# A change to a kernel

A Trainium2 kernel in raw Bass. Each change is traced through the code before it is run; then its result is given, and at the end why.

## The inputs

From the reference program:

~~~python
kernel_name = 'mk_gnn_preln_d2_gnn_r64_d02b62'
~~~

The reference program's inputs, by name, type and shape:

~~~text
x: float32 [50000, 128]
src: int32 [25000]
dst: int32 [25000]
edge_attr_128: float32 [25000, 128]
L0_gnn_W_pre: float32 [128, 256]
L0_gnn_b_pre: float32 [128]
L0_gnn_W_post: float32 [128, 1664]
L0_gnn_b_post: float32 [128]
L0_gnn_W_lin: float32 [128, 128]
L0_gnn_b_lin: float32 [128]
L1_gnn_W1: float32 [256, 256]
L1_gnn_b1: float32 [256]
L1_gnn_W2: float32 [256, 128]
L1_gnn_b2: float32 [128]
~~~

## The kernel

This version passes the check below. Parts that the changes do not touch are left out, as marked.

~~~python
import math
import concourse.bass as bass
from concourse import mybir
ALU = mybir.AluOpType
ACT = mybir.ActivationFunctionType
F32 = mybir.dt.float32
BF16 = mybir.dt.bfloat16
F32R = mybir.dt.float32r
I32 = mybir.dt.int32
P = 128
TILES = 4
CHUNK = P * TILES
# ... lines 13 to 16 left out
AGGS = 4
SCALERS = 3
MX, MN, ME, SD = range(AGGS)
def build(nc, x, src, dst, edge_attr, w_pre, b_pre, w_post, b_post, w_lin, b_lin, w1, b1, w2, b2, out):
# ... lines 21 to 23 left out
    assert F == P and HID == 2 * P and N >= CHUNK and N < FAR
    NODE_CHUNKS = -(-N // CHUNK)
    EDGE_CHUNKS = -(-E // CHUNK)
# ... lines 27 to 30 left out
    assert ROWS <= P and 5 * ROWS <= CHUNK and FULL_ROWS == ROWS - 1 and REST > 0
    LAST_EDGE_ROWS = E - (EDGE_CHUNKS - 1) * CHUNK
# ... lines 33 to 38 left out
    def sb(name, shape, dt=F32):
        return nc.alloc_sbuf_tensor(name, shape, dt)
    bank = [nc.alloc_psum_tensor(f"bank{i}", [P, CHUNK], F32) for i in range(8)]
    comb_blocks = [((b - 1) // AGGS, (b - 1) % AGGS, bank[1 + b // 4][:, b % 4 * P:(b % 4 + 1) * P])
                   for b in range(1, 1 + AGGS * SCALERS)]
    sems = {}
    def sem(name):
        if name not in sems:
            sems[name] = nc.alloc_semaphore(name)
        return sems[name]
    ident = sb("ident", [P, P])
    w_pre_sb = sb("w_pre_sb", [P, 2 * P])
# ... lines 51 to 61 stand in the diff
    comb_lo = sb("comb_lo", [P, AGGS - 1, SCALERS, P], F32R)
    comb_sd = sb("comb_sd", [P, SCALERS, P])
    w1_hi = sb("w1_hi", [P, HID], F32R)
    w1_lo = sb("w1_lo", [P, HID], F32R)
    w2_sb = sb("w2_sb", [P, 2, P])
    w1_attr = sb("w1_attr", [P, HID])
    b1_col = sb("b1_col", [P, 2])
    b_pre_col = sb("b_pre_col", [P, 1])
    b_post_col = sb("b_post_col", [P, 1])
    b_post_wide = sb("b_post_wide", [P, P])
# ... lines 72 to 75 left out
    lone_std = sb("lone_std", [P, SCALERS, P])
# ... lines 77 to 79 left out
    b2_hi = sb("b2_hi", [PAIR, CHUNK], F32R)
    b2_rows = sb("b2_rows", [PAIR, CHUNK], F32R)
    attr_mean = sb("attr_mean", [P, 2, CHUNK])
# ... lines 83 to 86 left out
    runs = sb("runs", [P, 5, 2, CHUNK])
# ... lines 88 to 112 left out
    nh2t = sb("nh2t", [P, 2, CHUNK], F32R)
    nut = sb("nut", [P, 2, 2, CHUNK])
    nh2l = sb("nh2l", [P, 2, CHUNK], F32R)
# ... lines 116 to 127 left out
    w_post_sb = hs[:].rearrange("p s j f -> p (s j f)")[:, 0:13 * P]
    rows = sb("rows", [P, 4, TILES, 2 * P])
    nh, nx = rows[:, :, :, 0:P], rows[:, :, :, P:2 * P]
# ... lines 131 to 133 left out
    keep = sb("keep", [P, 4, CHUNK], BF16)
    reset = sb("reset", [P, 4, CHUNK], BF16)
    lift = sb("lift", [P, 4, CHUNK], BF16)
    inv = sb("inv", [P, 4, CHUNK])
    idx = sb("idx", [P, 4, 2, TILES], I32)
    stats_go = sb("stats_go", [P, 1])
    gather_go = sb("gather_go", [P, 1])
    oidx = sb("oidx", [P, 4, TILES], I32)
    amp_att = sb("amp_att", [P, 4, 2, TILES])
    hst = sb("hst", [P, 2, CHUNK])
    nht = hst
    hdt = sb("hdt", [P, 2, CHUNK], F32R)
    hdl = sb("hdl", [P, 2, CHUNK], F32R)
    bsq = sb("bsq", [P, 2, CHUNK])
    run_max, run_min, run_sum, run_sq, run_attr = (runs[:, q] for q in range(5))
    w1_sb = run_attr.rearrange("p b (k h) -> p (b k) h", h=HID)[:, 0:2, :]
# ... lines 150 to 156 stand in the diff
    part = sb("part", [P, 2, P])
    part2 = sb("part2", [P, 2, P])
    x1 = nx1
    h2 = nh2
    h2t = nh2t
    h2l = nh2l
    ut = nut
    eout = nout
    bn2 = sb("bn2", [P, 2, TILES, 6])
    mv2 = sb("mv2", [P, 2, TILES, 2])
# ... lines 167 to 169 left out
    NU, EU = 4, 4
# ... lines 171 to 196 left out
    def node_rows(ap, c, i):
        base = min(c * CHUNK, N - CHUNK) + i * (NU * CHUNK)
        return ap[bass.ds(base, CHUNK), :].rearrange("(p j) f -> p j f", j=TILES)
    with nc.Block() as block:
        @block.sync
        def _(sp):
# ... lines 203 to 215 left out
            sp.dma_start(w_pre_sb[:], w_pre).then_inc(w, 16)
            sp.dma_start(w_post_sb, w_post).then_inc(w, 16)
# ... lines 218 to 222 left out
            with nc.allow_non_contiguous_dma(reason="a bias as one value per partition"):
                sp.dma_start(b1_col[:], b1.rearrange("(k p) -> p k", p=P)).then_inc(w, 16)
                sp.dma_start(b_pre_col[:], b_pre.rearrange("(p a) -> p a", a=1)).then_inc(w, 16)
                sp.dma_start(b_post_col[:], b_post.rearrange("(p a) -> p a", a=1)).then_inc(w, 16)
            r = sem("rows_out")
            def node_step(k, i):
# ... lines 229 to 242 left out
                if node(c):
# ... lines 244 to 248 left out
                    sp.dma_start(node_rows(table, c, i), rows[:, c % 4]).then_inc(sem(f"n_tabled{c % 4}"), 16)
# ... lines 250 to 255 left out
            def edge_step(k, i):
                c = k + 4
                if edge(c):
# ... lines 259 to 264 left out
                    for dst_sb, row in ((keep, keep_row), (reset, reset_row), (lift, lift_row), (inv, inv_row)):
                        sp.dma_start(dst_sb[:, s, :],
                                     row[bass.ds(c * CHUNK + i * (EU * CHUNK), CHUNK)]
                                     .rearrange("(a w) -> a w", a=1).to_broadcast([P, CHUNK])).then_inc(m, 16)
                c = k + 2
                if edge(c):
# ... lines 271 to 274 left out
                    if c < EDGE_CHUNKS - 1:
                        rows = edge_attr[bass.ds(c * CHUNK + i * (EU * CHUNK), CHUNK), :]
                        sp.dma_start(attr[:, s], rows.rearrange("(j p) f -> p j f", p=P)).then_inc(a, 16)
                    else:
                        full = LAST_EDGE_ROWS // P
                        base = c * CHUNK
# ... lines 281 to 286 left out
        def _(pool):
            fixed = sem("ident_ready")
            pool.memset(ident[:], 0.0).then_inc(sem("ident_zero"), 1)
            pool.iota(pos_i, pattern=[[1, RW]], base=1, channel_multiplier=RW).then_inc(sem("pos_ready"), 1)
            pool.wait_ge(sem("ident_zero"), 1)
            pool.affine_select(out=ident[:], in_=ident[:], compare_op=ALU.not_equal, fill=1.0, base=0,
                               pattern=[[-1, P]], channel_multiplier=1).then_inc(sem("ident_ready"), 1)
            pool.wait_ge(sem("const_ready"), 2)
            def node_step(k, i):
                c = k
                if node(c):
# ... lines 298 to 301 left out
                        pool.wait_ge(sem("weights_in"), 16 * 13)
                    pool.tensor_tensor(nx1b[:, c % 4], nx1[:, c % 2], b2_all[:], ALU.add).then_inc(sem("n_x1b"), 1)
                c = k + 2
                if node(c):
                    pool.wait_ge(sem(f"n_in{c % 4}"), 16 * (c // 4 + 1) + 16 * i)
                    if c >= 2:
                        pool.wait_ge(sem("n_x1"), c - 1 + NU * i)
                    pool.wait_ge(sem("n_rs1"), c + 1 + NU * i)
                    pool.tensor_tensor(nxc[:, c % 2], nx[:, c % 4], lone_const[:], ALU.add).then_inc(sem("n_xc"), 1)
                    for j in (2, 3):
# ... lines 312 to 322 stand in the diff
                if edge(c):
                    pool.wait_ge(sem(f"e_gathered{c % 4}"), 16 * 2 * TILES * (c // 4 + 1) + 16 * 2 * TILES * i)
                    if c == 0:
                        pool.wait_ge(sem("n_x1"), NODE_CHUNKS)
                    if c >= 2:
                        pool.wait_ge(sem("e_mixed"), TILES * (c - 1) + TILES * EU * i)
                    pool.tensor_tensor(xdc[:, c % 2], xd[:, c % 4], edge_const[:], ALU.add).then_inc(sem("e_xdc"), 1)
# ... lines 330 to 337 stand in the diff
                    pool.wait_ge(sem("e_out"), c + 1 + EU * i)
                    if c == 0:
                        for n in range(2):
                            pool.wait_ge(sem(f"n_stored{n}"), 16 * ((NODE_CHUNKS - n + 1) // 2))
                    if c >= 4:
                        pool.wait_ge(sem(f"e_scattered{c % 4}"), 16 * TILES * (c // 4) + 16 * TILES * i)
                    t = bass.ds(2 * c + (2 * EU) * i, 2)
                    pool.tensor_copy(oidx[:, c % 4].rearrange("p (r h) -> p r h", h=2), index[:, 2, t, :]).then_inc(sem("e_oidx"), 1)
                c = k + 4
                if edge(c):
# ... lines 348 to 358 left out
                        pool.wait_ge(sem("e_turned_d"), c - 3 + EU * i)
                        pool.wait_ge(sem("e_xdc"), c - 3 + EU * i)
                    t = bass.ds(2 * c + (2 * EU) * i, 2)
                    pool.tensor_copy(idx[:, s].rearrange("p w (r h) -> p w r h", h=2), index[:, 0:2, t, :]).then_inc(sem("e_idx"), 1)
                    pool.wait_ge(sem("e_idx"), c + 1 + EU * i)
                    if edge(k - 2):
                        pool.wait_ge(sem("e_oidx"), k - 1 + EU * i)
                    pool.tensor_tensor(gather_go[:], eps_col[:], eps_col[:], ALU.add)
                    g = sem(f"e_gathered{s}")
                    for j in range(TILES):
                        for which, to, of in ((0, hs, table_halves), (1, rows, table)):
                            pool.indirect_dma_start(
                                out=to[:, s, j, :], out_offset=None, in_=of,
# ... lines 372 to 379 stand in the diff
                        pool.wait_ge(sem("e_oidx"), k - 1)
                    for j in range(TILES):
                        pool.indirect_dma_start(
                            out=out, out_offset=bass.IndirectOffsetOnAxis(ap=oidx[:, c % 4, j:j + 1], axis=0),
                            in_=eout[:, c % 2, j, :], in_offset=None,
                            bounds_check=N - 1, oob_is_err=False).then_inc(sem(f"e_scattered{c % 4}"), 16)
                c = k
                if edge(c):
                    pool.wait_ge(sem("e_attr_run"), c + 1 + EU * i)
                    if c >= 2:
                        pool.wait_ge(sem("e_u_psum"), 2 * (c - 1) + 2 * EU * i)
                    if c < 4:
                        pool.wait_ge(sem(f"e_masks_in{c % 4}"), 64)
                    pool.tensor_tensor(attr_mean[:, c % 2, :], run_attr[:, c % 2, :], inv[:, c % 4, :],
                                       ALU.mult).then_inc(sem("e_attr_mean"), 1)
            run_passes(pool, node_step, edge_step)
            for s in range(4):
                pool.wait_ge(sem(f"e_scattered{s}"), 16 * TILES * ((EDGE_CHUNKS - s + 3) // 4))
        @block.tensor
        def _(pe):
# ... lines 400 to 406 stand in the diff
            pe.wait_ge(sem("row_carry_ready"), 1)
            pe.transpose(bank[6][0:ROWS, 0:1], row_carry[0:1, 0:ROWS], ident[0:1, 0:1]).then_inc(sem("carry_psum"), 1)
            pe.wait_ge(sem("weights_copied"), 1)
            for b in range(13):
# ... lines 411 to 416 stand in the diff
                pe.wait_ge(sem("to_turn_ready"), n + 1)
                for h, to in ((0, bank[0]), (1, bank[7])):
# ... lines 419 to 424 stand in the diff
            for s in range(SCALERS):
# ... lines 426 to 431 stand in the diff
                    pe.wait_ge(sem("n_norm1"), c + 1 + NU * i)
                    pe.wait_ge(sem("n_norm1_act"), c + 1 + NU * i)
                    pe.wait_ge(sem("n_norm1_pool"), c + 1 + NU * i)
                    if c >= 1:
                        pe.wait_ge(sem("n_ht"), c + NU * i)
                    for j in range(TILES):
                        mm = pe.transpose(bank[0][:, j * P:(j + 1) * P], nh[:, c % 4, j, :], ident[:])
                    mm.then_inc(sem("n_turn1"), 1)
                c = k - 1
                if node(c):
# ... lines 442 to 444 left out
                    for j in range(TILES):
                        mm = pe.transpose(bank[2][:, j * P:(j + 1) * P], nh2[:, c % 2, j, :], ident[:])
                    mm.then_inc(sem("n_turn2"), 1)
                c = k - 3
                if node(c):
# ... lines 450 to 452 left out
                    for j in range(TILES):
                        for m in range(2):
                            mm = pe.matmul(bank[5][:, j * P:(j + 1) * P], nut[:, c % 2, m, j * P:(j + 1) * P], w2_sb[:, m, :],
                                           start=(m == 0), stop=(m == 1))
                    mm.then_inc(sem("n_out_psum"), 1)
                c = k + 1
                if node(c):
# ... lines 460 to 462 left out
                    for j in range(TILES):
                        mm = pe.matmul(bank[1][:, j * P:(j + 1) * P], nht[:, c % 2, j * P:(j + 1) * P], comb_x[:],
                                       start=True, stop=True)
                    mm.then_inc(sem("n_y_psum"), 1)
                c = k - 2
                if node(c):
                    pe.wait_ge(sem("n_h2l"), c + 1 + NU * i)
                    for m in range(2):
                        if c >= 1:
                            pe.wait_ge(sem("n_ut"), 2 * c - 1 + m + 2 * NU * i)
                        cols = slice(m * P, (m + 1) * P)
                        pe.matmul(bank[6 + m][:], w1_lo[:, cols], nh2t[:, c % 2, :], start=True, stop=False)
                        pe.matmul(bank[6 + m][:], w1_hi[:, cols], nh2t[:, c % 2, :], start=False, stop=False)
                        pe.matmul(bank[6 + m][:], w1_hi[:, cols], nh2l[:, c % 2, :], start=False, stop=True).then_inc(sem("n_u_psum"), 1)
            def layer0(c, j, i):
                acc = bank[5 + j % 2]
# ... lines 479 to 486 left out
                cols = slice(j * P, (j + 1) * P)
                for a in (MX, MN, ME):
                    hi, lo = agg_hi[:, c % 2, a, cols], agg_lo[:, c % 2, a, cols]
                    w_hi, w_lo = (w[:, a].rearrange("p s f -> p (s f)") for w in (comb_hi, comb_lo))
                    if j == 0:
                        pe.wait_ge(sem(f"e_hi{a}"), c + 1 + EU * i)
                    pe.matmul(acc[:, 0:SCALERS * P], hi, w_lo, start=(a == MX), stop=False, skip_group_check=True)
                    pe.matmul(acc[:, 0:SCALERS * P], hi, w_hi, start=False, stop=False, skip_group_check=True)
                    if j == 0:
                        pe.wait_ge(sem(f"e_lo{a}"), c + 1 + EU * i)
                    pe.matmul(acc[:, 0:SCALERS * P], lo, w_hi, start=False, stop=False, skip_group_check=True)
                if j == 0:
# ... lines 499 to 507 stand in the diff
                if edge(c):
                    pe.wait_ge(sem(f"e_gathered{c % 4}"), 16 * 2 * TILES * (c // 4 + 1) + 16 * 2 * TILES * i)
                    if c == 0:
                        pe.wait_ge(sem("n_ht"), NODE_CHUNKS)
                        pe.wait_ge(sem("n_x1"), NODE_CHUNKS)
                    if c >= 3:
                        pe.wait_ge(sem("e_h2l"), c - 2 + EU * i)
# ... lines 515 to 520 stand in the diff
                        mm = pe.transpose(bank[1][:, j * P:(j + 1) * P], hd[:, c % 4, j, :], ident[:])
                    mm.then_inc(sem("e_turned_d"), 1)
                c = k
                if edge(c):
                    pe.wait_ge(sem(f"e_attr_in{c % 2}"),
                               16 * (c // 2 + 1) + 8 * EU * i + (16 if c == EDGE_CHUNKS - 1 else 0))
                    if c == 0:
                        pe.wait_ge(sem("n_h2l"), NODE_CHUNKS)
                    if c >= 1:
                        pe.wait_ge(sem("e_attr_run"), c + EU * i)
# ... lines 531 to 551 stand in the diff
                c = k - 1
                if edge(c):
                    pe.wait_ge(sem("e_norm2"), c + 1 + EU * i)
                    if not edge(k + 1) and c >= 1:
                        pe.wait_ge(sem("e_h2l"), c + EU * i)
                    for j in range(TILES):
                        mm = pe.transpose(bank[0][:, j * P:(j + 1) * P], h2[:, c % 2, j, :], ident[:])
                    mm.then_inc(sem("e_turned2"), 1)
                c = k
                if edge(c):
                    layer0(c, 2, i)
                c = k - 1
                if edge(c):
# ... lines 565 to 568 left out
                    for m, b in ((0, 7), (1, 1)):
                        if c >= 1:
                            pe.wait_ge(sem("e_ut"), 2 * c - 1 + m + 2 * EU * i)
                        cols = slice(m * P, (m + 1) * P)
                        pe.matmul(bank[b][:], w1_attr[:, cols], attr_mean[:, c % 2, :], start=True, stop=False)
                        pe.matmul(bank[b][:], w1_lo[:, cols], h2t[:, c % 2, :], start=False, stop=False)
                        pe.matmul(bank[b][:], w1_hi[:, cols], h2t[:, c % 2, :], start=False, stop=False)
                        if m == 0:
                            pe.wait_ge(sem("e_h2l"), c + 1 + EU * i)
                        pe.matmul(bank[b][:], w1_hi[:, cols], h2l[:, c % 2, :], start=False,
# ... lines 579 to 583 left out
                if edge(c):
                    pe.wait_ge(sem("e_ut"), 2 * (c + 1) + 2 * EU * i)
                    pe.matmul(bank[7][:], ones[:], b2_rows[:], start=True, stop=False, skip_group_check=True)
                    for j in range(TILES):
                        for m in range(2):
                            mm = pe.matmul(bank[7][:, j * P:(j + 1) * P], ut[:, c % 2, m, j * P:(j + 1) * P], w2_sb[:, m, :],
                                           start=False, stop=(m == 1), skip_group_check=True)
                    mm.then_inc(sem("e_out_psum"), 1)
            run_passes(pe, node_step, edge_step)
        @block.scalar
        def _(act):
            act.wait_ge(sem("count_ready"), 1)
            act.activation(to_turn[0:ROWS, 3, :], count[0:ROWS, :], ACT.Ln, bias=1.0).then_inc(sem("amp_ready"), 1)
            act.wait_ge(sem("eps_ready"), 1)
            act.wait_ge(sem("comb_ready"), 1)
            act.activation(comb_x[:], bank[1][:, 0:P], ACT.Copy)
            for s, a, block_psum in comb_blocks:
                to = comb_sd[:, s, :] if a == SD else comb_hi[:, a, s, :]
                last = act.activation(to, block_psum, ACT.Copy)
            last.then_inc(sem("comb_copied"), 1)
            def node_step(k, i):
                c = k
                if node(c):
# ... lines 607 to 609 left out
                    act.activation(nsd2[:, c % 2, :], nmv2[:, c % 2, :, 1], ACT.Sqrt, bias=eps_col[:]).then_inc(sem("n_sd2"), 1)
# ... lines 611 to 623 left out
                if node(c):
# ... lines 625 to 627 left out
                    act.activation(nsd1[:, c % 2, :], nmv1[:, c % 4, :, 1], ACT.Sqrt, bias=eps_col[:]).then_inc(sem("n_sd1"), 1)
                c = k
                if node(c):
# ... lines 631 to 634 left out
                    for j in range(TILES):
                        last = act.activation(nh2[:, b, j, :], nx1[:, b, j, :], ACT.Identity,
                                              scale=nrs2[:, b, j:j + 1], bias=nms2[:, b, j:j + 1])
                    last.then_inc(sem("n_norm2"), 1)
                c = k + 2
                if node(c):
                    act.wait_ge(sem("n_ms1"), c + 1 + NU * i)
                    act.activation(nh[:, c % 4, 1, :], nx[:, c % 4, 1, :], ACT.Identity,
                                   scale=nrs1[:, c % 4, 1:2], bias=nms1[:, c % 4, :]).then_inc(sem("n_norm1_act"), 1)
                c = k - 2
                if node(c):
                    for m in range(2):
# ... lines 647 to 649 left out
                        act.activation(nut[:, c % 2, m, :], bank[6 + m][:], ACT.Relu, bias=b1_col[:, m:m + 1]).then_inc(sem("n_ut"), 1)
            def edge_step(k, i):
                c = k - 1
                if edge(c):
# ... lines 654 to 656 left out
                    act.activation(sd2[:, c % 2, :], mv2[:, c % 2, :, 1], ACT.Sqrt, bias=eps_col[:]).then_inc(sem("e_sd2"), 1)
                c = k + 1
                if edge(c):
# ... lines 660 to 665 left out
                    act.wait_ge(sem("e_turned_d"), c + 1 + EU * i)
                    if c >= 2:
                        act.wait_ge(sem("e_layer0"), TILES * (c - 1) + TILES * EU * i)
                    act.activation(hdt[:, c % 2, :], bank[1][:], ACT.Relu).then_inc(sem("e_hdt"), 1)
                c = k - 1
                if edge(c):
                    b = c % 2
                    act.wait_ge(sem("e_ms2"), c + 1 + EU * i)
                    if c >= 2:
                        act.wait_ge(sem("e_turned2"), c - 1 + EU * i)
                    for j in range(TILES):
                        last = act.activation(h2[:, b, j, :], x1[:, b, j, :], ACT.Identity,
                                              scale=rs2[:, b, j:j + 1], bias=ms2[:, b, j:j + 1])
                    last.then_inc(sem("e_norm2"), 1)
# ... lines 680 to 697 stand in the diff
                def hidden(m, b):
                    c = k - 1
                    act.wait_ge(sem("e_u_psum"), 2 * c + m + 1 + 2 * EU * i)
                    if c >= 2:
                        act.wait_ge(sem("e_out_psum"), c - 1 + EU * i)
                    act.activation(ut[:, c % 2, m, :], bank[b][:], ACT.Relu, bias=b1_col[:, m:m + 1]).then_inc(sem("e_ut"), 1)
                if edge(k - 1):
                    hidden(0, 7)
                c = k + 1
                if edge(c):
                    act.wait_ge(sem("e_mean_b"), c + 1 + EU * i)
# ... lines 709 to 723 stand in the diff
        @block.vector
        def _(dve):
            chain = sem("dve_setup")
            done = [0]
            def after(ins):
                ins.then_inc(chain, 1)
                done[0] += 1
                dve.wait_ge(chain, done[0])
            dve.memset(dst_i, FAR)
            dve.memset(src_i, 0).then_inc(sem("pad_written"), 1)
# ... lines 734 to 742 left out
            dve.tensor_scalar(to_turn[R, 0, :], src_i[R], 2.0, None, ALU.mult).then_inc(sem("to_turn_ready"), 1)
            after(dve.tensor_copy(dst_f[R], dst_i[R]))
            dve.tensor_scalar(to_turn[R, 1, :], dst_f[R, 1:RW + 1], float(N - 1), None, ALU.min).then_inc(sem("to_turn_ready"), 1)
            dve.tensor_tensor(first[R], dst_f[R, 1:RW + 1], dst_f[R, 0:RW], ALU.not_equal)
            after(dve.tensor_tensor(final[R], dst_f[R, 1:RW + 1], dst_f[R, 2:RW + 2], ALU.not_equal))
            dve.tensor_scalar(keep_sb[R], first[R], -1.0, 1.0, ALU.mult, ALU.add)
            dve.tensor_scalar(reset_sb[R], first[R], RESET, None, ALU.mult)
            dve.tensor_scalar(lift_sb[R], first[R], -RESET, None, ALU.mult)
            after(dve.tensor_tensor(start_mark[R], first[R], pos1[R], ALU.mult))
            dve.tensor_tensor_scan(start_scan[R], start_mark[R], start_mark[R], 0.0, ALU.max, ALU.max).then_inc(sem("start_scanned"), 1)
            after(dve.tensor_scalar(far_sb[R], pos1[R], float(FAR), None, ALU.add))
            after(dve.tensor_tensor(far_diff[R], dst_f[R, 1:RW + 1], far_sb[R], ALU.subtract))
            after(dve.tensor_tensor(far_pick[R], far_diff[R], final[R], ALU.mult))
            dve.tensor_tensor(to_turn[R, 2, :], far_pick[R], far_sb[R], ALU.add).then_inc(sem("to_turn_ready"), 1)
# ... lines 757 to 763 stand in the diff
            dve.tensor_tensor_scan(row_carry[0:1, 1:ROWS], row_max[0:1, 0:ROWS - 1], row_max[0:1, 0:ROWS - 1], 0.0,
                                   ALU.max, ALU.max).then_inc(sem("row_carry_ready"), 1)
            dve.wait_ge(sem("weights_in"), 16 * 13)
            dve.tensor_copy(b_post_wide[:], b_post_col[:].to_broadcast([P, P])).then_inc(sem("b_post_ready"), 1)
            dve.wait_ge(sem("carry_psum"), 1)
            after(dve.tensor_copy(carry_col[R], bank[6][0:ROWS, 0:1]))
            after(dve.tensor_scalar(seg_start[R], start_scan[R], carry_col[R], None, ALU.max))
            dve.scalar_tensor_tensor(count[R], pos1[R], 1.0, seg_start[R], ALU.add, ALU.subtract).then_inc(sem("count_ready"), 1)
            dve.wait_ge(sem("count_ready"), 1)
            dve.reciprocal(inv_count[R], count[R]).then_inc(sem("masks_done"), 1)
            dve.wait_ge(sem("amp_ready"), 1)
            dve.reciprocal(to_turn[R, 4, :], to_turn[R, 3, :]).then_inc(sem("to_turn_ready"), 2)
            def node_step(k, i):
# ... lines 777 to 790 left out
                if node(k + 2):
                    c = k + 2
                    dve.wait_ge(sem("n_rs1"), c + 1 + NU * i)
                    dve.scalar_tensor_tensor(nms1[:, c % 4, :], nmv1[:, c % 4, 1, 0:1], -1.0, nrs1[:, c % 4, 1:2],
                                             ALU.mult, ALU.mult).then_inc(sem("n_ms1"), 1)
# ... lines 796 to 800 left out
                if node(k + 2):
                    c = k + 2
                    dve.tensor_scalar(nh[:, c % 4, 0, :], nx[:, c % 4, 0, :], nmv1[:, c % 4, 0, 0:1], nrs1[:, c % 4, 0:1],
                                      ALU.subtract, ALU.mult).then_inc(sem("n_norm1"), 1)
                if node(k):
                    b = k % 2
                    dve.wait_ge(sem("n_rs2"), k + 1 + NU * i)
                    dve.scalar_tensor_tensor(nms2[:, b, :], nmv2[:, b, :, 0], -1.0, nrs2[:, b, :],
                                             ALU.mult, ALU.mult).then_inc(sem("n_ms2"), 1)
                if node(k - 1):
# ... lines 811 to 814 left out
                    dve.scalar_tensor_tensor(nh2l[:, c % 2, :], bank[2][:], 0.0, nh2t[:, c % 2, :],
                                             ALU.max, ALU.subtract).then_inc(sem("n_h2l"), 1)
                if node(k - 3):
# ... lines 818 to 822 left out
                    dve.tensor_tensor(nout[:, b], bank[5][:].rearrange("p (j f) -> p j f", j=TILES), nx1b[:, c % 4],
                                      ALU.add).then_inc(sem("n_out"), 1)
                if node(k + 1):
# ... lines 826 to 831 left out
                    dve.tensor_tensor(nx1[:, b], bank[1][:].rearrange("p (j f) -> p j f", j=TILES), nxc[:, b],
                                      ALU.add).then_inc(sem("n_x1"), 1)
# ... lines 834 to 837 left out
                if node(k + 3):
                    c, b = k + 3, (k + 3) % 2
                    dve.wait_ge(sem("n_sd1"), c + 1 + NU * i)
                    dve.reciprocal(nrs1[:, c % 4, :], nsd1[:, b, :]).then_inc(sem("n_rs1"), 1)
                if node(k + 1):
                    c, b = k + 1, (k + 1) % 2
                    dve.wait_ge(sem("n_bn2"), c + 1 + NU * i)
                    dve.memset(stats_go[:], 0.0)
                    for j in range(TILES):
                        last = dve.bn_aggr(nmv2[:, b, j, :], nbn2[:, b, j, :])
# ... lines 848 to 856 stand in the diff
            b2_wide = b2_all[:].rearrange("p j f -> p (j f)")
            dve.tensor_copy(b2_hi[:], b2_wide[0:PAIR])
            after(dve.tensor_scalar(b2_rows[:], b2_wide[0:PAIR], 0.0, None, ALU.mult))
            dve.tensor_copy(b2_rows[0:1, :], b2_hi[0:1, :])
            dve.tensor_tensor(b2_rows[LOW:LOW + 1, :], b2_wide[LOW:LOW + 1], b2_hi[LOW:LOW + 1, :], ALU.subtract)
            dve.wait_ge(sem("const_psum"), 1)
# ... lines 863 to 868 stand in the diff
                last = dve.tensor_tensor(lone_const[:, j, :], bank[6][:, 0:P], edge_const[:, j, :], ALU.add)
            last.then_inc(sem("const_ready"), 1)
# ... lines 871 to 878 stand in the diff
            dve.wait_ge(sem("turned"), 1)
            for h, turned in ((0, bank[0]), (1, bank[7])):
                dve.tensor_copy(index[:, :, :, h], turned[:, 0:3 * ROWS].rearrange("p (n r) -> p n r", r=ROWS)).then_inc(
                    sem("turned_out"), 1)
                dve.tensor_copy(scale[:, :, :, h], turned[:, 3 * ROWS:5 * ROWS].rearrange("p (n r) -> p n r", r=ROWS)).then_inc(
                    sem("turned_out"), 1)
            def mix_amp(c, j, i):
                acc = bank[5 + j % 2]
                dve.wait_ge(sem("e_layer0"), TILES * c + j + 1 + TILES * EU * i)
                if j == 0:
                    dve.wait_ge(sem("e_xdc"), c + 1 + EU * i)
                    dve.wait_ge(sem("e_scale"), c + 1 + EU * i)
                dve.scalar_tensor_tensor(part[:, j % 2, :], acc[:, P:2 * P], amp_att[:, c % 4, 0, j:j + 1],
                                         xdc[:, c % 2, j, :], ALU.mult, ALU.add).then_inc(sem("e_part"), 1)
            def mix_att(c, j, i):
                acc = bank[5 + j % 2]
                dve.wait_ge(sem("e_part"), TILES * c + j + 1 + TILES * EU * i)
                dve.scalar_tensor_tensor(part2[:, j % 2, :], acc[:, 2 * P:3 * P], amp_att[:, c % 4, 1, j:j + 1],
                                         part[:, j % 2, :], ALU.mult, ALU.add).then_inc(sem("e_part2"), 1)
            def mix_plain(c, j, i):
                acc = bank[5 + j % 2]
# ... lines 900 to 902 left out
                dve.tensor_tensor(x1[:, c % 2, j, :], acc[:, 0:P], part2[:, j % 2, :], ALU.add).then_inc(sem("e_mixed"), 1)
            def low_part(a, rows, c, i):
                dve.wait_ge(sem(f"e_hi{a}"), c + 1 + EU * i)
                dve.tensor_tensor(agg_lo[:, c % 2, a, :], rows, agg_hi[:, c % 2, a, :],
                                  ALU.subtract).then_inc(sem(f"e_lo{a}"), 1)
            def edge_step(k, i):
                have, ahead, behind = edge(k), edge(k + 1), edge(k - 1)
                if edge(k - 2):
# ... lines 911 to 917 left out
                    dve.tensor_tensor(eout[:, b], bank[7][:].rearrange("p (j f) -> p j f", j=TILES), x1[:, c % 2],
                                      ALU.add).then_inc(sem("e_out"), 1)
# ... lines 920 to 925 left out
                if behind:
                    c, b = k - 1, (k - 1) % 2
                    dve.wait_ge(sem("e_rs2"), c + 1 + EU * i)
                    dve.scalar_tensor_tensor(ms2[:, b, :], mv2[:, b, :, 0], -1.0, rs2[:, b, :],
                                             ALU.mult, ALU.mult).then_inc(sem("e_ms2"), 1)
                if ahead:
                    c, b = k + 1, (k + 1) % 2
                    dve.wait_ge(sem("e_hdt"), c + 1 + EU * i)
                    dve.scalar_tensor_tensor(hdl[:, b, :], bank[1][:], 0.0, hdt[:, b, :],
                                             ALU.max, ALU.subtract).then_inc(sem("e_hdl"), 1)
                if have:
# ... lines 937 to 941 left out
                    if c >= 2:
                        dve.wait_ge(sem("e_attr_mean"), c - 1 + EU * i)
                    before = run_attr[:, 1 - b, CHUNK - 1:CHUNK] if c else 0.0
                    dve.tensor_tensor_scan(run_attr[:, b, :], keep[:, s, :], bank[2][:], before,
                                           ALU.mult, ALU.add).then_inc(sem("e_attr_run"), 1)
                    mix_amp(c, 0, i)
                if have:
                    mix_att(k, 0, i)
                if have:
                    mix_plain(k, 0, i)
# ... lines 952 to 968 stand in the diff
                    dve.wait_ge(sem("e_h2t"), p + 1 + EU * i)
                    if p >= 2:
                        dve.wait_ge(sem("e_u_psum"), 2 * (p - 1) + 2 * EU * i)
# ... lines 972 to 977 stand in the diff
                    if c >= 1:
                        dve.wait_ge(sem(f"e_lo{ME}"), c + EU * i)
# ... lines 980 to 1010 stand in the diff
                    mix_amp(k, 2, i)
                if ahead:
                    low_part(ME, mean_b[:], k + 1, i)
                if have:
                    mix_att(k, 2, i)
                    mix_plain(k, 2, i)
                if have:
                    c, b = k, k % 2
                    mix_amp(c, 3, i)
                    mix_att(c, 3, i)
# ... lines 1021 to 1047 left out
~~~

## The check

Each version is built for the chip and then run in the instruction-level simulator with its race detector on. The run must end, and the outputs must be finite and agree with the reference within bounds. A version can fail by a data race, a semaphore race, a deadlock, NaN or inf, wrong values, a read of memory that it has not written, or a refusal by the build. The simulator fills memory that was never written with NaN and refuses most reads of bytes that still belong to an earlier tile.

## Change 1, to the kernel above

~~~diff
--- before.py
+++ after.py
@@ -51,11 +51,9 @@
     attr = sb("attr", [P, 2, TILES, P])
     w_lin_sb = sb("w_lin_sb", [P, P])
     w_lin_t = sb("w_lin_t", [P, P])
-    wd_t = sb("wd_t", [P, P])
-    wd_hi = sb("wd_hi", [P, P], F32R)
-    wd_lo = sb("wd_lo", [P, P], F32R)
-    comb_x_hi = sb("comb_x_hi", [P, P], F32R)
-    comb_x_lo = sb("comb_x_lo", [P, P], F32R)
+    part_sum = sb("part_sum", [P, SCALERS, P])
+    comb_h_hi = sb("comb_h_hi", [P, SCALERS, P], F32R)
+    comb_h_lo = sb("comb_h_lo", [P, SCALERS, P], F32R)
     ws_t = sb("ws_t", [P, P])
     comb_x = sb("comb_x", [P, P])
     comb_hi = sb("comb_hi", [P, AGGS - 1, SCALERS, P], F32R)
@@ -150,7 +148,6 @@
     mean_b = sb("mean_b", [P, CHUNK])
     mean_b2 = sb("mean_b2", [P, CHUNK])
     var = sb("var", [P, CHUNK])
-    whole = sb("whole", [P, 2, CHUNK])
     agg_hi = sb("agg_hi", [P, 2, AGGS - 1, CHUNK], F32R)
     agg_lo = sb("agg_lo", [P, 2, AGGS - 1, CHUNK], F32R)
     agg_sd = sb("agg_sd", [P, 2, CHUNK])
@@ -312,11 +309,11 @@
                         last = pool.tensor_scalar(nh[:, c % 4, j, :], nx[:, c % 4, j, :], nmv1[:, c % 4, j, 0:1],
                                                   nrs1[:, c % 4, j:j + 1], ALU.subtract, ALU.mult)
                     last.then_inc(sem("n_norm1_pool"), 1)
-            def low_part(a, c, i):
+            def low_part(a, rows, c, i):
                 pool.wait_ge(sem(f"e_hi{a}"), c + 1 + EU * i)
                 if c >= 2:
                     pool.wait_ge(sem("e_layer0"), TILES * (c - 1) + TILES * EU * i)
-                pool.tensor_tensor(agg_lo[:, c % 2, a, :], whole[:, a, :], agg_hi[:, c % 2, a, :],
+                pool.tensor_tensor(agg_lo[:, c % 2, a, :], rows[:, c % 2, :], agg_hi[:, c % 2, a, :],
                                    ALU.subtract).then_inc(sem(f"e_lo{a}"), 1)
             def edge_step(k, i):
                 c = k + 1
@@ -330,8 +327,8 @@
                     t = bass.ds(2 * c + (2 * EU) * i, 2)
                     pool.tensor_copy(amp_att[:, c % 4].rearrange("p w (r h) -> p w r h", h=2), scale[:, :, t, :]).then_inc(sem("e_scale"), 1)
                 if k == -1:
-                    low_part(MX, 0, i)
-                    low_part(MN, 0, i)
+                    low_part(MX, run_max, 0, i)
+                    low_part(MN, run_min, 0, i)
                 c = k - 2
                 if edge(c):
                     pool.wait_ge(fixed, 1)
@@ -372,8 +369,8 @@
                                 in_offset=bass.IndirectOffsetOnAxis(ap=idx[:, s, which, j:j + 1], axis=0)).then_inc(g, 16)
                 c = k + 1
                 if edge(c) and k >= 0:
-                    low_part(MX, c, i)
-                    low_part(MN, c, i)
+                    low_part(MX, run_max, c, i)
+                    low_part(MN, run_min, c, i)
                 c = k - 2
                 if edge(c):
                     if not edge(k + 4):
@@ -400,7 +397,6 @@
             pe.wait_ge(sem("ident_ready"), 1)
             pe.wait_ge(sem("weights_in"), 16 * 13)
             pe.transpose(bank[0][:, 0:P], w_lin_sb[:], ident[:])
-            pe.transpose(bank[0][:, P:2 * P], w_pre_sb[:, 0:P], ident[:])
             pe.transpose(bank[0][:, 2 * P:3 * P], w_pre_sb[:, P:2 * P], ident[:]).then_inc(sem("weights_turned"), 1)
             pe.wait_ge(sem("start_scanned"), 1)
             pe.transpose(bank[7][0:1, 0:ROWS], start_scan[0:ROWS, RW - 1:RW], ident[0:ROWS, 0:ROWS]).then_inc(sem("row_max_psum"), 1)
@@ -411,6 +407,11 @@
                 mm = pe.matmul(bank[1 + b // 4][:, b % 4 * P:(b % 4 + 1) * P], w_post_sb[:, b * P:(b + 1) * P], w_lin_t[:],
                                start=True, stop=True)
             mm.then_inc(sem("comb_ready"), 1)
+            for s in range(SCALERS):
+                for a in (MX, MN, ME):
+                    b = 1 + s * AGGS + a
+                    pe.matmul(bank[5][:, (1 + s) * P:(2 + s) * P], w_post_sb[:, b * P:(b + 1) * P], w_lin_t[:],
+                              start=(a == MX), stop=(a == ME))
             pe.wait_ge(sem("b_post_ready"), 1)
             pe.matmul(bank[5][:, 0:P], b_post_wide[:], w_lin_t[:], start=True, stop=True).then_inc(sem("const_psum"), 1)
             for n in range(5):
@@ -419,6 +420,13 @@
                     mm = pe.transpose(to[:, n * ROWS:(n + 1) * ROWS], to_turn[0:ROWS, n, h * P:(h + 1) * P],
                                       ident[0:ROWS, 0:ROWS])
             mm.then_inc(sem("turned"), 1)
+            pe.wait_ge(sem("part_sum_ready"), 1)
+            for s in range(SCALERS):
+                to = bank[5][:, s * P:(s + 1) * P]
+                mm = pe.matmul(to, w_pre_sb[:, 0:P], part_sum[:, s, :], start=True, stop=(s > 0))
+                if s == 0:
+                    mm = pe.matmul(to, w_post_sb[:, 0:P], w_lin_t[:], start=False, stop=True)
+            mm.then_inc(sem("comb_h_psum"), 1)
             pe.wait_ge(sem("comb_copied"), 1)
             pe.wait_ge(sem("lone_std_ready"), 1)
             pe.wait_ge(sem("count_ready"), 1)
@@ -426,6 +434,7 @@
                 mm = pe.matmul(bank[6][:, 0:P], lone_std[:, s, :], comb_sd[:, s, :], start=(s == 0), stop=(s == SCALERS - 1))
             mm.then_inc(sem("const_psum"), 1)
             pe.wait_ge(sem("turned_out"), TURNS)
+            pe.wait_ge(sem("comb_h_out"), 1)
             def node_step(k, i):
                 c = k + 1
                 if node(c):
@@ -499,9 +508,9 @@
                     pe.wait_ge(sem("e_std"), c + 1 + EU * i)
                 pe.matmul(acc[:, 0:SCALERS * P], agg_sd[:, c % 2, cols], comb_sd[:].rearrange("p s f -> p (s f)"),
                           start=False, stop=False, skip_group_check=True)
-                for h, w in ((hdt, comb_x_lo), (hdl, comb_x_hi), (hdt, comb_x_hi)):
-                    mm = pe.matmul(acc[:, 0:P], h[:, c % 2, cols], w[:], start=False, stop=(w is comb_x_hi and h is hdt),
-                                   skip_group_check=True)
+                for h, w in ((hdt, comb_h_lo), (hdl, comb_h_hi), (hdt, comb_h_hi)):
+                    mm = pe.matmul(acc[:, 0:SCALERS * P], h[:, c % 2, cols], w[:].rearrange("p s f -> p (s f)"),
+                                   start=False, stop=(w is comb_h_hi and h is hdt), skip_group_check=True)
                 mm.then_inc(sem("e_layer0"), 1)
             def edge_step(k, i):
                 c = k + 1
@@ -515,6 +524,8 @@
                     for j in range(TILES):
                         mm = pe.transpose(bank[0][:, j * P:(j + 1) * P], hs[:, c % 4, j, :], ident[:])
                     mm.then_inc(sem("e_turned_s"), 1)
+                    if c >= 1:
+                        pe.wait_ge(sem("e_hdl"), c + EU * i)
                     if c >= 3:
                         pe.wait_ge(sem("e_ut"), 2 * (c - 2) + 2 * EU * i)
                     for j in range(TILES):
@@ -531,21 +542,14 @@
                     for j in range(TILES):
                         mm = pe.transpose(bank[2][:, j * P:(j + 1) * P], attr[:, c % 2, j, :], ident[:])
                     mm.then_inc(sem("e_turned_attr"), 1)
+                    pe.wait_ge(sem("e_hdl"), c + 1 + EU * i)
                     layer0(c, 0, i)
                 c = k + 1
                 if edge(c):
                     pe.wait_ge(sem("e_hst"), c + 1 + EU * i)
                     if c >= 1:
-                        pe.wait_ge(sem("e_sum"), c + EU * i)
                         pe.wait_ge(sem("e_bsq"), c + EU * i)
                     pe.matmul(bank[3][:], ws_t[:], hst[:, c % 2, :], start=True, stop=True).then_inc(sem("e_b_psum"), 1)
-                    pe.wait_ge(sem("e_hdt"), c + 1 + EU * i)
-                    if c >= 1:
-                        pe.wait_ge(sem(f"e_whole{ME}"), c + EU * i)
-                    pe.matmul(bank[4][:], wd_lo[:], hdt[:, c % 2, :], start=True, stop=False)
-                    pe.matmul(bank[4][:], wd_hi[:], hdt[:, c % 2, :], start=False, stop=False)
-                    pe.wait_ge(sem("e_hdl"), c + 1 + EU * i)
-                    pe.matmul(bank[4][:], wd_hi[:], hdl[:, c % 2, :], start=False, stop=True).then_inc(sem("e_a_psum"), 1)
                 c = k
                 if edge(c):
                     layer0(c, 1, i)
@@ -680,18 +684,21 @@
                 c = k + 1
                 if edge(c):
                     act.wait_ge(sem("e_b_psum"), c + 1 + EU * i)
+                    if c >= 1:
+                        act.wait_ge(sem("e_sum"), c + EU * i)
+                    act.activation(bank[4][:], bank[3][:], ACT.Identity, bias=b_pre_col[:]).then_inc(sem("e_b"), 1)
                     if c >= 2:
                         act.wait_ge(sem("e_sqsum"), c - 1 + EU * i)
-                    act.activation(bsq[:, c % 2, :], bank[3][:], ACT.Square).then_inc(sem("e_bsq"), 1)
+                    act.activation(bsq[:, c % 2, :], bank[3][:], ACT.Square, bias=b_pre_col[:]).then_inc(sem("e_bsq"), 1)
                 c = k - 1
                 if edge(c):
                     act.wait_ge(sem("e_turned2"), c + 1 + EU * i)
                     if c >= 2:
                         act.wait_ge(sem("e_u_psum"), 2 * (c - 1) + 2 * EU * i)
                     act.activation(h2t[:, c % 2, :], bank[0][:], ACT.Relu).then_inc(sem("e_h2t"), 1)
-                def high_part(a, rows):
+                def high_part(a, made, rows):
                     c = k + 1
-                    act.wait_ge(sem(f"e_whole{a}"), c + 1 + EU * i)
+                    act.wait_ge(sem(made), c + 1 + EU * i)
                     if c >= 2:
                         act.wait_ge(sem("e_layer0"), TILES * (c - 1) + TILES * EU * i)
                     act.activation(agg_hi[:, c % 2, a, :], rows, ACT.Copy).then_inc(sem(f"e_hi{a}"), 1)
@@ -709,15 +716,15 @@
                     if c >= 1:
                         act.wait_ge(sem("e_var"), c + EU * i)
                     act.activation(mean_b2[:], mean_b[:], ACT.Square).then_inc(sem("e_mean_b2"), 1)
-                    high_part(MX, whole[:, MX, :])
+                    high_part(MX, "e_max", run_max[:, c % 2, :])
                 if edge(k - 1):
                     hidden(1, 1)
                 c = k + 1
                 if edge(c):
-                    high_part(MN, whole[:, MN, :])
+                    high_part(MN, "e_min", run_min[:, c % 2, :])
                     act.wait_ge(sem("e_var"), c + 1 + EU * i)
                     act.activation(var[:], var[:], ACT.Relu).then_inc(sem("e_var_pos"), 1)
-                    high_part(ME, mean_b[:])
+                    high_part(ME, "e_mean_b", mean_b[:])
                     act.wait_ge(sem("e_var_pos"), c + 1 + EU * i)
                     act.activation(agg_sd[:, c % 2, :], var[:], ACT.Sqrt, bias=eps_col[:]).then_inc(sem("e_std"), 1)
             run_passes(act, node_step, edge_step)
@@ -757,7 +764,6 @@
             dve.memset(row_carry[:], 0.0)
             dve.wait_ge(sem("weights_turned"), 1)
             dve.tensor_copy(w_lin_t[:], bank[0][:, 0:P])
-            dve.tensor_copy(wd_t[:], bank[0][:, P:2 * P])
             dve.tensor_copy(ws_t[:], bank[0][:, 2 * P:3 * P]).then_inc(sem("weights_copied"), 1)
             dve.wait_ge(sem("row_max_psum"), 1)
             after(dve.tensor_copy(row_max[0:1, R], bank[7][0:1, 0:ROWS]))
@@ -848,9 +854,7 @@
                     last.then_inc(sem("n_mv2"), 1)
             dve.tensor_copy(w1_attr[:], w1_sb[:, 1, :])
             dve.wait_ge(sem("weights_copied"), 1)
-            dve.tensor_copy(wd_hi[:], wd_t[:])
             after(dve.tensor_copy(w1_hi[:], w1_sb[:, 0, :]))
-            dve.tensor_tensor(wd_lo[:], wd_t[:], wd_hi[:], ALU.subtract)
             dve.tensor_tensor(w1_lo[:], w1_sb[:, 0, :], w1_hi[:], ALU.subtract)
             dve.wait_ge(sem("lone_std_ready"), 1)
             dve.tensor_scalar(ones[:], lone_std[0:PAIR, 0, :], 0.0, 1.0, ALU.mult, ALU.add)
@@ -863,6 +867,8 @@
             for j in range(TILES):
                 last = dve.tensor_tensor(edge_const[:, j, :], bank[5][:, 0:P], b_lin_all[:], ALU.add)
             last.then_inc(sem("const_ready"), 1)
+            dve.tensor_copy(part_sum[:].rearrange("p s f -> p (s f)"),
+                            bank[5][:, P:(1 + SCALERS) * P]).then_inc(sem("part_sum_ready"), 1)
             dve.wait_ge(sem("const_ready"), 1)
             dve.wait_ge(sem("const_psum"), 2)
             for j in range(TILES):
@@ -871,8 +877,10 @@
             node_step(-3, 0)
             node_step(-2, 0)
             dve.wait_ge(sem("comb_copied"), 1)
-            after(dve.tensor_copy(comb_x_hi[:], comb_x[:]))
-            dve.tensor_tensor(comb_x_lo[:], comb_x[:], comb_x_hi[:], ALU.subtract)
+            comb_h_psum = bank[5][:, 0:SCALERS * P].rearrange("p (s f) -> p s f", f=P)
+            dve.wait_ge(sem("comb_h_psum"), 1)
+            after(dve.tensor_copy(comb_h_hi[:], comb_h_psum))
+            dve.tensor_tensor(comb_h_lo[:], comb_h_psum, comb_h_hi[:], ALU.subtract).then_inc(sem("comb_h_out"), 1)
             for s, a, block_psum in comb_blocks:
                 if a != SD:
                     dve.tensor_tensor(comb_lo[:, a, s, :], block_psum, comb_hi[:, a, s, :], ALU.subtract)
@@ -952,17 +960,20 @@
                 c, b, s = k + 1, (k + 1) % 2, (k + 1) % 4
                 end = slice(CHUNK - 1, CHUNK)
                 if ahead:
-                    dve.wait_ge(sem("e_bsq"), c + 1 + EU * i)
+                    dve.wait_ge(sem("e_b"), c + 1 + EU * i)
                     dve.wait_ge(sem(f"e_masks_in{s}"), 64 * (c // 4 + 1) + 64 * i)
                     if c < 2:
                         dve.wait_ge(sem("n_out"), NODE_CHUNKS - 1 + c)
                     if c:
                         dve.wait_ge(sem("e_sqsum"), c + EU * i)
-                    dve.tensor_tensor_scan(run_max[:, b, :], reset[:, s, :], bank[3][:],
+                    if c >= 2:
+                        dve.wait_ge(sem(f"e_lo{MX}"), c - 1 + EU * i)
+                        dve.wait_ge(sem(f"e_lo{MN}"), c - 1 + EU * i)
+                    dve.tensor_tensor_scan(run_max[:, b, :], reset[:, s, :], bank[4][:],
                                            run_max[:, 1 - b, end] if c else 0.0, ALU.add, ALU.max).then_inc(sem("e_max"), 1)
-                    dve.tensor_tensor_scan(run_min[:, b, :], lift[:, s, :], bank[3][:],
+                    dve.tensor_tensor_scan(run_min[:, b, :], lift[:, s, :], bank[4][:],
                                            run_min[:, 1 - b, end] if c else 0.0, ALU.add, ALU.min).then_inc(sem("e_min"), 1)
-                    dve.tensor_tensor_scan(run_sum[:, b, :], keep[:, s, :], bank[3][:],
+                    dve.tensor_tensor_scan(run_sum[:, b, :], keep[:, s, :], bank[4][:],
                                            run_sum[:, 1 - b, end] if c else 0.0, ALU.mult, ALU.add).then_inc(sem("e_sum"), 1)
                 if behind:
                     p = k - 1
@@ -972,6 +983,7 @@
                     dve.scalar_tensor_tensor(h2l[:, p % 2, :], bank[0][:], 0.0, h2t[:, p % 2, :],
                                              ALU.max, ALU.subtract).then_inc(sem("e_h2l"), 1)
                 if ahead:
+                    dve.wait_ge(sem("e_bsq"), c + 1 + EU * i)
                     dve.tensor_tensor_scan(run_sq[:, b, :], keep[:, s, :], bsq[:, b, :],
                                            run_sq[:, 1 - b, end] if c else 0.0, ALU.mult, ALU.add).then_inc(sem("e_sqsum"), 1)
                     dve.wait_ge(sem("e_sum"), c + 1 + EU * i)
@@ -980,31 +992,17 @@
                     dve.tensor_tensor(mean_b[:], run_sum[:, b, :], inv[:, s, :], ALU.mult).then_inc(sem("e_mean_b"), 1)
                 if have:
                     mix_amp(k, 1, i)
-                if ahead:
-                    dve.wait_ge(sem("e_a_psum"), c + 1 + EU * i)
-                    dve.wait_ge(sem("e_max"), c + 1 + EU * i)
-                    if c >= 1:
-                        dve.wait_ge(sem(f"e_lo{MX}"), c + EU * i)
-                    dve.scalar_tensor_tensor(whole[:, MX, :], bank[4][:], b_pre_col[:], run_max[:, b, :],
-                                             ALU.add, ALU.add).then_inc(sem(f"e_whole{MX}"), 1)
                 if have:
                     mix_att(k, 1, i)
                 if ahead:
-                    dve.wait_ge(sem("e_min"), c + 1 + EU * i)
-                    if c >= 1:
-                        dve.wait_ge(sem(f"e_lo{MN}"), c + EU * i)
-                    dve.scalar_tensor_tensor(whole[:, MN, :], bank[4][:], b_pre_col[:], run_min[:, b, :],
-                                             ALU.add, ALU.add).then_inc(sem(f"e_whole{MN}"), 1)
+                    dve.wait_ge(sem("e_sqsum"), c + 1 + EU * i)
+                    if c >= 1:
+                        dve.wait_ge(sem("e_std"), c + EU * i)
+                    dve.tensor_tensor(var[:], run_sq[:, b, :], inv[:, s, :], ALU.mult).then_inc(sem("e_sq_mean"), 1)
                 if have:
                     mix_plain(k, 1, i)
                 if ahead:
-                    dve.wait_ge(sem("e_sqsum"), c + 1 + EU * i)
-                    if c >= 1:
-                        dve.wait_ge(sem("e_std"), c + EU * i)
-                    dve.tensor_tensor(var[:], run_sq[:, b, :], inv[:, s, :], ALU.mult).then_inc(sem("e_sq_mean"), 1)
                     dve.wait_ge(sem("e_mean_b2"), c + 1 + EU * i)
-                    dve.scalar_tensor_tensor(mean_b[:], bank[4][:], b_pre_col[:], mean_b[:],
-                                             ALU.add, ALU.add).then_inc(sem(f"e_whole{ME}"), 1)
                     dve.wait_ge(sem("e_sq_mean"), c + 1 + EU * i)
                     dve.tensor_tensor(var[:], var[:], mean_b2[:], ALU.subtract).then_inc(sem("e_var"), 1)
                 if have:
~~~

### Trace

**Step 1, the hunks in order.**
- Allocations: `wd_t`, `wd_hi`, `wd_lo`, `comb_x_hi`, `comb_x_lo` and `whole` go. `part_sum`, `comb_h_hi`, `comb_h_lo` come, each [P,3,P].
- Pool: `low_part` reads `run_max`/`run_min` slot `c % 2` instead of `whole`.
- PE setup: the `w_pre_sb[:, 0:P]` transpose goes. Nine matmuls go into bank 5 columns P..4P. After `part_sum_ready`, four go into bank 5 columns 0..3P. PE also waits `comb_h_out`.
- PE `layer0`: the h terms cover 3P columns with `comb_h_*`.
- PE edge: `e_hdl` waits are added before the bank 1 transposes and before `layer0(c, 0)`. The bank 4 matmuls and the bank 3 wait on `e_sum` go.
- ACT: bank 3 plus bias goes into bank 4 (`e_b`), and `bsq` gets the bias. `high_part` waits `e_max`, `e_min`, `e_mean_b`.
- DVE: setup copies change. Scans read bank 4 and wait `e_lo` at c-1. The `e_whole*` instructions go, and `var` moves earlier.

**Step 2, space and algebra.** Removed per partition: 5·512 + 4096 = 6656 bytes. Added: 3·1536 = 4608. Space shrinks.

The destination term was Wd·x added to max, min and mean. Its effect per scaler is x.T · Wd.T · (comb MX + MN + ME). The first loop uses `b = 1 + s * AGGS + a`, so s=0 takes blocks 1,2,3, s=1 takes 5,6,7, s=2 takes 9,10,11. That matches `comb_blocks`, where SD is 4, 8, 12. The second uses lhsT `w_pre_sb[:, 0:P]`, which gives Wd.T · part_sum. For s=0 it adds `w_post_sb[:, 0:P]` against `w_lin_t`, the old `comb_x`. Columns P..2P and 2P..3P then feed `mix_amp` and `mix_att`, which scale them. The algebra holds. The std needs no Wd, as a shift cancels.

The bias moves before the scans: max(b+bp) = max(b)+bp, and sum·inv gives mean+bp. The variance uses (b+bp)² and (mean+bp)², both shifted. ScalarE computes func(in+bias), so Square gets the bias inside.

**Step 3, accumulation bits in bank 5.** Does one `start` spoil another group? In the first loop group s=0 runs MX, MN, ME before s=1 starts, and clearing bits leaves data. The b_post matmul into 0..P starts last, and none of P..4P accumulates afterwards. In the second loop s=0 issues start, then start=False onto the same columns, before s=1 starts. All groups are closed in sequence.

**Step 4, setup ordering.** DVE waits for `const_psum` (1), reads bank 5 0..P for `edge_const`, then copies P..4P with `part_sum_ready`. VectorE is FIFO, so PE's wait covers both reads before it overwrites. PE raises `comb_h_psum`, then `const_psum` to 2. DVE needs 2 for `lone_const`, runs `node_step(-3)` and `(-2)`, waits `comb_h_psum`, copies `comb_h_hi` under `after`, subtracts and raises `comb_h_out`. Is there a cycle? PE's `comb_h_out` wait stands after `turned_out`, which DVE raises later than this block, and `turned` was raised earlier by PE. PE waited on that DVE stretch already. No cycle shows; the omitted setup lines stay unjudged.

Bank 5 is next written by the node matmul, after `comb_h_out`.

`w_post_sb` aliases `hs` and is now read later. Pool starts its steps after `const_ready` 2, which follows `const_psum` 2, hence follows the PE reads. The gathers cannot overtake them.

**Step 5, bank 1, whose wait went with the bank 4 matmuls.** At step k PE transposes hd of chunk k+1 into bank 1; ACT makes `hdt`, DVE makes `hdl` from bank 1. The old code waited `e_hdl` for chunk k+1 within the step. The same step later writes bank 1 in the m=1 matmuls of chunk k-1. The new waits reach `e_hdl` only for chunk k. Is the m=1 write loose? For k=3: DVE step 3 does `hdl` of chunk 4, then later `h2l` of chunk 2. PE's m=0 pass waits `e_h2l` at c+1 = 3 before m=1 begins. That increment follows `hdl` of chunk 4 on a FIFO engine, and `hdl` waited for `e_hdt` 5. Both readers are finished.

The next transposes (chunk k+1) wait `e_hdl` k+1, which covers chunk k. At k=-1, c=0 there is no wait, and `n_x1` covers the nodes. On the tail, with no `edge(k + 1)`, the last `hdl` was already waited for by `layer0(c, 0)`.

`layer0` itself reads `hdt` and `hdl` of chunk k behind `e_hdl` k+1. DVE raised that in step k-1, so neither race nor cycle.

**Step 6, banks 3 and 4.** In the edge steps bank 3 has only ACT readers now. Identity precedes Square in the queue, and PE waits `e_bsq` c. Bank 4: ACT waits `e_sum` c before writing, after the max, min and sum scans of chunk c-1; DVE waits `e_b` c+1. ScalarE may write fp32 to PSUM. In setup bank 4 holds block 12, which ACT itself copies out. A [P,1] bias from `b_pre_col` needs its DMA: ACT waited `comb_ready`, which follows PE's `weights_in` 16·13, the count DVE also uses.

**Step 7, run slots.** Chunk 2 overwrites slot 0 of chunk 0. DVE waits `e_lo{MX}` and `e_lo{MN}` at 1; each pool subtraction waited for its `e_hi`, so ACT's read is over too. In loop pass i both sides carry EU·i. Pool makes chunk c-2's part in step c-3, two steps before, so nothing circles.

The removed `e_max`/`e_min` waits also ordered the scan's carry from the preceding chunk. Does that leave a stale read? The retained `e_sqsum` c wait stands before the scans, and `run_sq` is issued after all three, so their writes are finished.

**Step 8, mean and var.** `mean_b` is written once per chunk. Its next write waits `e_lo{ME}` c, which implies `e_hi{ME}`, and ACT's square comes earlier in its FIFO. `var` keeps its `e_sqsum` and `e_std` waits before the write, and the subtraction still waits for `e_mean_b2` and `e_sq_mean`. The moved multiply sits before `mix_plain(k, 1)`, and `e_std` c comes from ACT's preceding step. ACT's `hidden(0, 7)` waits on PE's m=0 result, which needs `h2l`, issued by DVE earlier. Progress holds.
`bsq` keeps `e_sqsum` c-1 and the scan waits `e_bsq` c+1.

**Step 9, legality and precision.** The new matmuls are at most 384 columns in one bank. DVE's subtraction has one PSUM and one SBUF input. Pool touches only SBUF. The high/low split of `comb_h` keeps three products. The bias adds slight cancellation to the variance, likely small.

**Step 10, forecast.** No fault was found. The riskiest access is the m=1 write to bank 1 after the removed `e_hdl` wait; `pe.wait_ge(sem("e_h2l"), c + 1 + EU * i)` under m == 0 closes it through DVE order. What remains is omitted lines and rounding. The version is expected to pass.

Verdict before the run: it passes the check (chance of passing: 85 in 100).

### Result

The version passed the check. It also gave the right result on a Trainium2 chip.

## Why change 1 passed

A near version failed with a data race:

~~~text
PsumBankConflict: PSUM bank conflict (core 0): PE WRITE(bank1) and the earlier Activation READ(bank1) both use PSUM bank 1, partitions 0-31, and nothing orders them: the earlier instruction is Activation instruction #1094 and engine PE is only synchronized with Activation instructions through #1093.
Prior Instruction I-4525 : ACT Activation wait:S[e_turned_d]>=1 out=[dt.float32r@hdt_set:[[1024, 128], [1, 512]]] in=[dt.float32@bank1_set:[[512, 128], [1, 512]], 0, 1, 0] func=ActivationFunctionType.Relu  update:S[e_hdt]++1
[cut]
~~~

From that version to this one:

~~~diff
--- before.py
+++ after.py
@@ -525,4 +525,6 @@
                         mm = pe.transpose(bank[0][:, j * P:(j + 1) * P], hs[:, c % 4, j, :], ident[:])
                     mm.then_inc(sem("e_turned_s"), 1)
+                    if c >= 1:
+                        pe.wait_ge(sem("e_hdl"), c + EU * i)
                     if c >= 3:
                         pe.wait_ge(sem("e_ut"), 2 * (c - 2) + 2 * EU * i)
~~~

The easiest place to break is bank 1. The old step waited `e_hdt` and `e_hdl` at `c + 1` around the bank 4 matmuls, and those waits left with them. At k = 0 the PE transposes chunk 1's `hd` into bank 1, while chunk 0's copy there is read by ACT for `hdt` and by DVE for `hdl`. The `e_hdl` wait in front of `layer0(c, 0, i)` comes after those transposes, too late to protect them.

`if c >= 1: pe.wait_ge(sem("e_hdl"), c + EU * i)` closes it. At c = 1, i = 0 it needs 1, and DVE raises that only after its own read of bank 1, which waited for `e_hdt`. Both readers are then finished.

The near version lacks only this wait. Its message names a PE write to bank 1 against I-4525, the ACT Relu with `S[e_turned_d]>=1` and `S[e_hdt]++1`, so chunk 0's `hdt` read. The PE instruction is not named in the printed part; it is likely the first of chunk 1's transposes. PE was synchronized only through ACT #1093, one short of #1094.

The deciding rule, from the PSUM skill page, is that two engines must not access one bank and quadrant at once; the message names bank 1, partitions 0-31, and demands an order. The near version on a chip: not run.

The trace in hindsight. The forecast was right. Step 5 decided it: it saw that the wait went with the bank 4 matmuls, and closed the transposes with "wait `e_hdl` k+1, which covers chunk k", the line the near version lacks. It also closed the later m = 1 write through `e_h2l`. Step 10 named the m = 1 write as riskiest; the near version's message points to the ACT read of `hdt`, likely met by the transposes. The pass settles step 4's doubt about left-out setup lines and step 9's about rounding, for the check's inputs.

To carry over. When a removed matmul takes its semaphore waits with it, list every later write by that engine into the banks those waits protected, and find for each a wait that stands before the write; one placed later in the same step does not help.
